# A change to a kernel

A Trainium2 kernel in raw Bass. Each change is traced through the code before it is run; then its result is given, and at the end why.

## The inputs

From the reference program:

~~~python
kernel_name = 'mk_seq_preln_d1_jaxref_r4_0dbe1c'
_drawn_inputs = setup_inputs
def setup_inputs(seed: int=0):
    np.random.seed(seed)
    _w = jnp.asarray
    def _L0_attn_setup():
        import jax, jax.numpy as jnp
        import numpy as np
        import math
        D_MODEL = 256
        NUM_HEADS = 16
        HEAD = D_MODEL // NUM_HEADS
        EPS = 1e-05
        def _layernorm(x, w, b):
            mean = jnp.mean(x, axis=-1, keepdims=True)
            var = jnp.var(x, axis=-1, keepdims=True)
            return (x - mean) * w / jnp.sqrt(var + EPS) + b
        key = jax.random.key(seed)
        ks = jax.random.split(key, 5)
        x = jax.random.normal(ks[0], (2, 512, D_MODEL), dtype=jnp.float32)
        wq = jax.random.uniform(ks[1], (NUM_HEADS, D_MODEL, HEAD), dtype=jnp.float32) * 0.02
        wk = jax.random.uniform(ks[2], (NUM_HEADS, D_MODEL, HEAD), dtype=jnp.float32) * 0.02
        wv = jax.random.uniform(ks[3], (NUM_HEADS, D_MODEL, HEAD), dtype=jnp.float32) * 0.02
        wo = jax.random.uniform(ks[4], (D_MODEL, D_MODEL), dtype=jnp.float32) * 0.02
        ln_w = jnp.ones((D_MODEL,), dtype=jnp.float32)
        ln_b = jnp.zeros((D_MODEL,), dtype=jnp.float32)
        return {'x': x, 'ln_w': ln_w, 'ln_b': ln_b, 'wq': wq, 'wk': wk, 'wv': wv, 'wo': wo}
    _L0_attn_in = _L0_attn_setup()
    def _L0_ffn_setup():
        import jax, jax.numpy as jnp
        import numpy as np
        B, T, E, C, H, G = (2, 512, 8, 256, 512, 16)
        key = jax.random.key(seed)
        ks = jax.random.split(key, 7)
        return {'hidden_states': jax.random.normal(ks[0], (B, T, C), jnp.float32), 'w_red': jax.random.normal(ks[1], (C, G), jnp.float32) * 0.02, 'wg': jax.random.normal(ks[2], (E, G), jnp.float32), 'W1': jax.random.normal(ks[3], (E, C, H), jnp.float32) * 0.02, 'b1': jax.random.normal(ks[4], (E, H), jnp.float32) * 0.02, 'W2': jax.random.normal(ks[5], (E, H, C), jnp.float32) * 0.02, 'b2': jax.random.normal(ks[6], (E, C), jnp.float32) * 0.02}
    _L0_ffn_in = _L0_ffn_setup()
    _d = {'L0_attn_x': _L0_attn_in['x'], 'L0_attn_ln_w': _L0_attn_in['ln_w'], 'L0_attn_ln_b': _L0_attn_in['ln_b'], 'L0_attn_wq': _L0_attn_in['wq'], 'L0_attn_wk': _L0_attn_in['wk'], 'L0_attn_wv': _L0_attn_in['wv'], 'L0_attn_wo': _L0_attn_in['wo'], 'L0_ffn_w_red': _L0_ffn_in['w_red'], 'L0_ffn_wg': _L0_ffn_in['wg'], 'L0_ffn_W1': _L0_ffn_in['W1'], 'L0_ffn_b1': _L0_ffn_in['b1'], 'L0_ffn_W2': _L0_ffn_in['W2'], 'L0_ffn_b2': _L0_ffn_in['b2']}
    _x0 = _d['L0_attn_x']
    _d['L0_attn_x'] = jax.random.normal(jax.random.fold_in(jax.random.key(seed), 1), (8, 1024, 256), dtype=_x0.dtype)
    del _x0
    return _d
def setup_inputs(seed=0):
    import zlib
    import numpy as np
    out = dict(_drawn_inputs(seed))
    spreads = {'L0_attn_ln_w': (1.0, 0.6), 'L0_attn_ln_b': (0.0, 0.404)}
    factors = {'L0_attn_wq': 8.0,
     'L0_attn_wk': 8.0,
     'L0_attn_wv': 8.0,
     'L0_attn_wo': 8.0,
     'L0_ffn_w_red': 7.83,
     'L0_ffn_wg': 7.818,
     'L0_ffn_W1': 7.767,
     'L0_ffn_b1': 64.0,
     'L0_ffn_W2': 7.547,
     'L0_ffn_b2': 200.0}
    for name, (base, spread) in spreads.items():
        noise = np.random.default_rng([zlib.crc32(name.encode()), seed]).standard_normal(out[name].shape)
        drawn = base * np.exp(spread * noise) if base else spread * noise
        out[name] = jnp.asarray(drawn.astype(out[name].dtype))
    for name, factor in factors.items():
        out[name] = (out[name] * factor).astype(out[name].dtype)
    return out
~~~

## The kernel

This version passes the check below. Parts that the changes do not touch are left out, as marked.

~~~python
from contextlib import ExitStack
import concourse.bass as bass
from concourse import mybir
P = 128
F32 = mybir.dt.float32
BF16 = mybir.dt.bfloat16
I32 = mybir.dt.int32
U32 = mybir.dt.uint32
ALU = mybir.AluOpType
ACT = mybir.ActivationFunctionType
X = mybir.AxisListType.X
B, S, D = 8, 1024, 256
H, HD = 16, 16
NTOK = B * S
DK = D // P
E, FF, RED = 8, 512, 16
FK = FF // P
EPS = 1e-5
CH = 512
CT = CH // P
NCH = NTOK // CH
PARTS = 3
GH = 4
GROUPS = B * H // GH
PAIRS = GROUPS // 2
# ... lines 26 to 28 left out
KROWS = 6 * HD
MROWS = KROWS + PARTS
MASK = -1e30
REGION = NTOK + P
ROWW = D + 4
TILES = NTOK // P + E
NOWHERE = NTOK + P
def lin(i, u, n, k, q=0):
    return i * (n * k) + (u * k + q)
def wait(eng, sem, value):
    if isinstance(value, int) and value <= 0:
        return
    eng.wait_ge(sem, value)
def wait_alone(eng, sem, value, passed):
    wait(eng, sem, value)
    if not isinstance(value, int):
        eng.sem_inc(passed, 1)
def build(nc, x, ln_w, ln_b, wq, wk, wv, wo, w_red, wg, W1, b1, W2, b2, out):
# ... lines 47 to 49 left out
    xz_dram = nc.dram_tensor("xz_dram", (NCH, CH, D), F32, kind="Internal").ap()
    attn_dram = nc.dram_tensor("attn_dram", (PAIRS, S, P), F32, kind="Internal").ap()
    dealt = nc.dram_tensor("dealt", (E * REGION + P, ROWW), F32, kind="Internal").ap()
    with ExitStack() as ctx:
        def sb(name, shape, dt=F32):
            return ctx.enter_context(nc.sbuf_tensor(name, shape, dt))
        def sem(name):
            return ctx.enter_context(nc.semaphore(name))
        psum = ctx.enter_context(nc.psum_tensor("psum", [P, 8, 512], F32))
        c = dict(
            ident=sb("ident", [P, P]), identb=sb("identb", [P, P], BF16),
# ... lines 61 to 75 left out
        mlp(nc, psum, c["ident"], s_weights, w1, w2, b1s, b2s, tile_row, tile_expert, dealt, out)
def projections(nc, psum, c, s_wo, x, ln_w, ln_b, wq, wk, wv, wo, w_red, wg,
                qparts, kparts, vrows, xz_dram):
    with ExitStack() as ctx:
        def sb(name, shape, dt=F32):
            return ctx.enter_context(nc.sbuf_tensor(name, shape, dt))
        def sem(name):
            return ctx.enter_context(nc.semaphore(name))
        ident, identb, mask, below, ones = c["ident"], c["identb"], c["mask"], c["below"], c["ones"]
        lnw, lnb, minus_half = c["lnw"], c["lnb"], c["minus_half"]
# ... lines 86 to 89 left out
        xz = sb("xz", [P, 2, CT, D])
# ... lines 91 to 94 left out
        stats = sb("stats", [P, CT, 6])
        mv = sb("mv", [P, 2, 2, CT, 2])
        ve = sb("ve", [P, 2, 2, CT])
# ... lines 98 to 108 left out
        var_ready, rstd_ready, ve_ready = sem("var_ready"), sem("rstd_ready"), sem("ve_ready")
        stats_ready, z_ready, yn_ready = sem("stats_ready"), sem("z_ready"), sem("yn_ready")
# ... lines 111 to 119 left out
        N2 = NCH // 2
# ... lines 121 to 125 left out
            def chunk(i, u, last=False):
                wait(sp, xz_ready, lin(i, u, 2, 1, 1))
                sp.dma_start(xz_dram[bass.ds(lin(i, u, 2, 1), 1)].rearrange("o (t p) d -> p (o t) d", p=P),
                             xz[:, u]).then_inc(xz_out[u], 16)
                if not last:
                    load_x(i + 1, u)
                for m in range(4):
                    wait(sp, part3, lin(i, u, 2, 4, m + 1))
                    dst = (qparts if m < 2 else kparts)[:, bass.ds(i + (m % 2) * B, 1), :, u * CH:(u + 1) * CH]
                    sp.dma_start(dst.rearrange("a o p n -> p (o a) n"), parts[:, u, m]).then_inc(parts_out[u], 16)
                wait(sp, v_copied, lin(i, u, 2, 2, 2))
                for half in range(2):
                    dst = vrows[bass.ds(i + half * B, 1), u * CH:(u + 1) * CH]
                    sp.dma_start(dst.rearrange("o (t p) n -> p (o t) n", p=P),
                                 vsb[:, u, :, half * 8:half * 8 + 8, :].rearrange("p t h w -> p t (h w)")
                                 ).then_inc(v_out[u], 16)
# ... lines 142 to 176 left out
            def chunk(i, u):
                for norm in range(2):
                    wait_alone(pool, var_ready, lin(i, u, 2, 2, norm + 1), passed)
                    pool.tensor_scalar(ve[:, u, norm], mv[:, u, norm, :, 1], EPS, None, ALU.add).then_inc(ve_ready, 1)
                    wait(pool, ve_ready, lin(i, u, 2, 2, norm + 1))
                    pool.tensor_tensor(rstd[:, u, norm], ve[:, u, norm], minus_half[:, :], ALU.pow).then_inc(rstd_ready, 1)
                wait(pool, xz_out[u], lin(i, 0, 1, 16))
                wait(pool, z_ready, lin(i, u, 2, 1, 1))
                pool.tensor_tensor(xz[:, u], xt[:, u], z[:, u], ALU.add).then_inc(xz_ready, 1)
# ... lines 186 to 209 left out
            dve.tensor_copy(c["wr"][:, :, :], psum[:, 2, 0:DK * E].rearrange("p (k e) -> p k e", k=DK)
                            ).then_inc(s_rc, 1)
# ... lines 212 to 309 left out
        def _(pe):
# ... lines 311 to 316 left out
            last.then_inc(s_rp, 1)
# ... lines 318 to 320 left out
            last.then_inc(s_rp, 1)
            pe.wait_ge(s_rc, 7)
            def turn(i, u):
                wait(pe, yn_ready, lin(i, u, 2, 1, 1))
                wait(pe, yT_ready, lin(i, u, 2, 1))
                for k in range(DK):
                    for t in range(CT):
                        last = pe.transpose(psum[:, 6 + k, t * P:(t + 1) * P], yn[:, u, t, k * P:(k + 1) * P],
                                            ident[:, :])
                last.then_inc(turned, 1)
            def project(i, u):
                wait(pe, yT_ready, lin(i, u, 2, 1, 1))
                for m in range(4):
                    wait(pe, rest_ready, lin(i, u, 2, 4, m - 3))
                    for k in range(DK):
                        last = pe.matmul(psum[:, m], wqkv[:, m // 2, k, (m % 2) * P:(m % 2 + 1) * P],
                                         yT[:, u, k], start=(k == 0), stop=(k == DK - 1))
                    last.then_inc(qk_ready, 1)
                for t in range(CT):
                    if t % 2 == 0:
                        wait(pe, v_copied, lin(i, u, 2, 2, t // 2 - 1))
                    for k in range(DK):
                        last = pe.matmul(psum[:, 4 + t // 2, (t % 2) * D:(t % 2 + 1) * D],
                                         yT[:, u, k, t * P:(t + 1) * P], wqkv[:, 2, k],
                                         start=(k == 0), stop=(k == DK - 1))
                    if t % 2:
                        last.then_inc(v_ready, 1)
# ... lines 348 to 351 left out
            with pe.Fori(1, N2) as i:
# ... lines 353 to 355 left out
                turn(i, 1)
            project(N2 - 1, 1)
# ... lines 358 to 373 stand in the diff
    with ExitStack() as ctx:
        def sb(name, shape, dt=F32):
            return ctx.enter_context(nc.sbuf_tensor(name, shape, dt))
        def sem(name):
            return ctx.enter_context(nc.semaphore(name))
        ident, identb, mask = c["ident"], c["identb"], c["mask"]
        qst = sb("qst", [P, GU, 2, GH, CH], BF16)
        kst = sb("kst", [P, GU, GH, S], BF16)
        vst = sb("vst", [P, 2, ST, GH * VW])
        pT = sb("pT", [P, 3, GH, CH])
# ... lines 384 to 394 left out
        filled, drained = sem("filled"), sem("drained")
        m_split, m_chain = sem("m_split"), sem("m_chain")
        st_ready, exp_done, masked, pv_done = sem("st_ready"), sem("exp_done"), sem("masked"), sem("pv_done")
# ... lines 398 to 410 stand in the diff
                group(0, g)
            with eng.Fori(1, NG - 1) as i:
                for g in range(GU):
                    group(i, g)
            for g in range(GU):
                group(NG - 1, g, last=(g == GU - 1))
        @block.sync
        def _(sp):
            def load_stack(i, g):
                i, g = i + g // GU, g % GU
                pair, h0 = lin(i, g // 2, 2, 1), (g % 2) * GH * HD
                heads = slice(h0, h0 + GH * HD)
                row = 0
                for part, times in Q_ROWS:
                    for k in range(times):
                        for half in range(2):
                            src = qparts[part, bass.ds(pair, 1), heads, half * CH:(half + 1) * CH].rearrange(
                                "o (h e) n -> e (o h) n", e=HD)
                            sp.dma_start(qst[row + k * HD:row + (k + 1) * HD, g, half], src).then_inc(stack_in[g], 16)
                        src = kparts[k, bass.ds(pair, 1), heads].rearrange("o (h e) n -> e (o h) n", e=HD)
                        sp.dma_start(kst[row + k * HD:row + (k + 1) * HD, g], src).then_inc(stack_in[g], 16)
                    row += times * HD
            def load_v(i, g):
                i, g = i + g // GU, g % GU
                src = vrows[bass.ds(lin(i, g // 2, 2, 1), 1), :, (g % 2) * GH * VW:(g % 2 + 1) * GH * VW]
                sp.dma_start(vst[:, g % 2], src.rearrange("o (t p) n -> p (o t) n", p=P)).then_inc(v_in[g % 2], 16)
            def load_max(i, g, half):
                wait(sp, m_split, lin(i, g, GU, 2, half + 1))
                for part in range(PARTS):
                    row = KROWS + part
# ... lines 441 to 447 stand in the diff
                             attn[:, buf]).then_inc(attn_out[buf], 16)
            def group(i, g, last=False):
                wait(sp, pv_done, lin(i, g, GU, NU))
                if not last:
# ... lines 452 to 459 left out
            sp.wait_ge(s_ones, 1)
# ... lines 461 to 466 left out
            for buf in range(2):
                sp.wait_ge(attn_out[buf], 16 * NG)
        @block.gpsimd
        def _(pool):
            passed = sem("pool_passed7")
            pool.memset(kst[96:MROWS], 1.0).then_inc(s_ones, 1)
            def group(i, g, last=False):
                diagonal = 0
# ... lines 475 to 481 stand in the diff
                    diagonal += 1
            over_groups(pool, group)
        @block.scalar
        def _(act):
            def evacuate(i, g, half):
# ... lines 487 to 502 stand in the diff
                          W1.rearrange("e (k p) f -> p e k f", p=P)).then_inc(s_weights, 16)
            act.dma_start(w2[:, :].rearrange("p (e k f) -> p e k f", e=E, k=FK),
# ... lines 505 to 507 left out
            act.dma_start(b2s[:, :], b2.rearrange("(o e) f -> o (e f)", o=1).broadcast_to([P, E * D])
# ... lines 509 to 512 left out
        def _(dve):
            def largest(g, k, buf, count):
                tile, h0, n = ITEMS[k]
                cols = (tile + 1) * P
                wait(dve, filled, count)
# ... lines 518 to 526 left out
                dve.tensor_reduce(dst, src, X, ALU.max, negate=True).then_inc(drained, 1)
            def split_max(i, g, half, buf, count):
                wait(dve, filled, count)
# ... lines 530 to 534 left out
                dve.tensor_tensor(mrest[:, :], turned, p1, ALU.subtract).then_inc(drained, 1)
                wait(dve, drained, count)
                dve.tensor_copy(p2, mrest[:, :]).then_inc(m_chain, 1)
                wait(dve, m_chain, lin(i, g, GU, 4, 2 * half + 2))
                dve.tensor_tensor(p3, mrest[:, :], p2, ALU.subtract).then_inc(m_split, 1)
            def normalise(i, g, half, buf, count):
                wait(dve, filled, count)
# ... lines 542 to 545 left out
                dve.reciprocal(rsum[:, half], src[:, :, :, HD]).then_inc(rsum_ready, 1)
                wait(dve, rsum_ready, lin(i, g, GU, 2, half + 2))
                dst = attn[:, (g4 // 2) % 2, half * CT:(half + 1) * CT, (g4 % 2) * GH * HD:(g4 % 2 + 1) * GH * HD]
                dve.tensor_tensor(dst.rearrange("p t (h d) -> p t h d", h=GH), src[:, :, :, 0:HD],
                                  rsum[:, half].rearrange("p t (h o) -> p t h o", o=1).broadcast_to([P, CT, GH, HD]),
                                  ALU.mult).then_inc(drained, 1)
            def drain(i, g, entry, buf, count):
                if entry in ("m0", "m1"):
                    split_max(i, g, int(entry[1]), buf, count)
                elif entry in ("o0", "o1"):
                    normalise(i, g, int(entry[1]), buf, count)
                else:
# ... lines 558 to 569 stand in the diff
            over_groups(dve, group)
            normalise(NG - 1, GU - 1, 1, END % 2, at(NG - 1, GU - 1, END - len(FIRST)))
        @block.tensor
        def _(pe):
            def first_pass(g, k, buf):
                tile, h0, n = ITEMS[k]
                b = g % GU
                cols = (tile + 1) * P
                buf = psum[:, 2 * buf:2 * buf + 2].rearrange("p b n -> p (b n)")
                for a in range(n):
                    h = h0 + a
                    at0 = a * cols if tile < 2 else a * 512
                    q = qst[0:KROWS, b, tile // CT, h, (tile % CT) * P:(tile % CT + 1) * P]
                    for t0 in range(0, cols, 512):
                        t1 = min(cols, t0 + 512)
                        pe.matmul(buf[:, at0 + t0:at0 + t1], q, kst[0:KROWS, b, h, t0:t1], start=True,
                                  stop=(t1 < cols), skip_group_check=True)
                    mm = pe.matmul(buf[:, at0 + cols - P:at0 + cols], identb[:, :], mask[:, :], start=False,
# ... lines 588 to 600 stand in the diff
                        mm = pe.transpose(psum[:, 2 * buf, t * P:(t + 1) * P], oT[:, int(entry[1]), t * P:(t + 1) * P],
                                          ident[:, :])
# ... lines 603 to 617 stand in the diff
                if n == 0:
                    wait(pe, v_in[g % 2], lin(i, g // 2, 2, 16, 16))
                if j == 0:
                    wait(pe, oT_ready, lin(i, g, GU, 2, half))
# ... lines 622 to 628 stand in the diff
                                   skip_group_check=True)
# ... lines 630 to 646 stand in the diff
            over_groups(pe, group)
            weigh(NG - 1, GU - 1, NU - 1)
            fill(NG - 1, GU - 1, "o1", END % 2, at(NG - 1, GU - 1, END - len(FIRST)))
def routing(nc, psum, c, s_wo, attn_dram, xz_dram, dealt, tile_row, tile_expert):
    with ExitStack() as ctx:
        def sb(name, shape, dt=F32):
            return ctx.enter_context(nc.sbuf_tensor(name, shape, dt))
# ... lines 654 to 663 stand in the diff
        mv = sb("mv_r", [P, 2, CT, 2])
        ve = sb("ve_r", [P, 2, CT])
# ... lines 666 to 668 left out
        expsum = sb("expsum", [P, CT])
        order = sb("order", [P, CT, E])
        first = sb("first", [P, CT, E])
# ... lines 672 to 678 stand in the diff
        slot8 = sb("slot8", [P, E], I32)
# ... lines 680 to 693 left out
        at_in = [sem(f"at_in{u}") for u in range(2)]
        xz_in = [sem(f"xz_in{u}") for u in range(2)]
        s_init = sem("s_init")
        a_turned, aT_ready, wo_ready, x1_ready = sem("a_turned"), sem("aT_ready"), sem("wo_ready"), sem("x1_ready")
        stats_ready, var_ready, rstd_ready, ve_ready = (
            sem("stats_ready2"), sem("var_ready2"), sem("rstd_ready2"), sem("ve_ready2"))
        h_ready, h_turned, hT_ready = sem("h_ready"), sem("h_turned"), sem("hT_ready")
# ... lines 701 to 727 stand in the diff
        @block.gpsimd
        def _(pool):
            passed = sem("pool_passed13")
# ... lines 731 to 745 left out
            pool.memset(nobody[:, :], 0.0).then_inc(s_init, 1)
# ... lines 747 to 837 stand in the diff
                    for before in range(t):
                        pe.matmul(psum[:, 7, t * E:(t + 1) * E], ones[:, :], chosen[:, before], start=False,
                                  stop=True, skip_group_check=True)
                for t in range(CT):
# ... lines 842 to 910 stand in the diff
                dve.tensor_scalar(token[:, :], token[:, :], float(CH), None, ALU.add)
# ... lines 912 to 928 stand in the diff
                done += 1
                ins.then_inc(step, 1)
                dve.wait_ge(step, done)
            dve.wait_ge(slot_ready, NCH)
            dve.tensor_tensor(slot8[:, :], counts[:, :], lane8[:, :], ALU.add).then_inc(s_tail, 1)
# ... lines 934 to 950 left out
def mlp(nc, psum, ident, s_weights, w1, w2, b1s, b2s, tile_row, tile_expert, dealt, out):
    with ExitStack() as ctx:
        def sb(name, shape, dt=F32):
            return ctx.enter_context(nc.sbuf_tensor(name, shape, dt))
        def sem(name):
            return ctx.enter_context(nc.semaphore(name))
        TU = 8
        NT = TILES // TU
        rows = sb("rows_m", [P, TU, ROWW])
        hn = sb("hn_m", [P, 2, D])
        hT = sb("hT_m", [P, 2, DK, P])
# ... lines 962 to 964 left out
        o1 = sb("o1", [P, 2, D])
        orow = sb("orow", [P, TU, D])
        token = sb("token_m", [P, TU, 1], I32)
        row_in = [sem(f"row_in{u}") for u in range(TU)]
        h_ready, h_turned, hT_ready = sem("h_ready3"), sem("h_turned3"), sem("hT_ready3")
# ... lines 970 to 972 left out
        sent = [sem(f"sent_m{u}") for u in range(TU)]
# ... lines 974 to 987 left out
        def _(sp):
            def tile(i, u):
                wait(sp, orow_ready, lin(i, u, TU, 1, 1 - TU))
                row = entry(sp, tile_row, i, u, E * REGION)
                sp.dma_start(rows[:, u], dealt[bass.ds(row, P), :]).then_inc(row_in[u], 16)
            over_tiles(sp, tile)
        @block.gpsimd
        def _(pool):
            passed = sem("pool_passed19")
# ... lines 997 to 1007 left out
            def normed(i, u):
                if beyond(i, u):
                    return
                n, u4 = lin(i, u, TU, 1), u % TU
                wait(dve, row_in[u4], lin(i + u // TU, 0, 1, 16, 16))
                wait(dve, h_turned, n - 1)
                dve.tensor_scalar(hn[:, u % 2], rows[:, u4, 0:D], rows[:, u4, D + 2:D + 3], rows[:, u4, D + 3:D + 4],
                                  ALU.subtract, ALU.mult).then_inc(h_ready, 1)
# ... lines 1016 to 1077 left out
            def turn_h(i, u):
                if beyond(i, u):
                    return
                n = lin(i, u, TU, 1)
                wait(pe, h_ready, n + 1)
                wait(pe, hT_ready, n - 1)
                for k in range(DK):
                    mm = pe.transpose(psum[:, u % 2, k * P:(k + 1) * P], hn[:, u % 2, k * P:(k + 1) * P], ident[:, :])
                mm.then_inc(h_turned, 1)
# ... lines 1087 to 1133 left out
~~~

## The check

Each version is built for the chip and then run in the instruction-level simulator with its race detector on. The run must end, and the outputs must be finite and agree with the reference within bounds. A version can fail by a data race, a semaphore race, a deadlock, NaN or inf, wrong values, a read of memory that it has not written, or a refusal by the build. The simulator fills memory that was never written with NaN and refuses most reads of bytes that still belong to an earlier tile.

## Change 1, to the kernel above

~~~diff
--- before.py
+++ after.py
@@ -358,16 +358,34 @@
 UNITS = [(0, j) for j in range(4)] + [(1, j) for j in range(8)]
 ITEMS = [(0, 0, 4), (1, 0, 4)] + [(i, h, 2) for i in (2, 3) for h in (0, 2)] + [
     (i, h, 1) for i in range(4, 8) for h in range(4)]
-ROTATION = [[20, 21], ["o1", "m1"], [], [], [0, 1, 2], [3, 4, 5], ["o0", 6, 7], [8, 9, 10], [11, 12, "m0"],
-            [13, 14, 15], [16, 17], [18, 19]]
-OWN = 4
-ENTRIES = sum(len(r) for r in ROTATION)
-FIRST = [0, 1, 2, 3, 4, 5, 6, "m0"] + list(range(7, 20))
-assert ENTRIES % 2 == 0
 NU = len(UNITS)
+EVACUATE = 14, 3
 SB = 3
 GU = 4
 NG = GROUPS // GU
+def columns(c, j):
+    return CH - max(0, j - 4 * c) * P
+STEPS = []
+for _n, _unit in enumerate(UNITS):
+    _heads = {4: [1] * 4, 3: [1] * 4, 2: [2, 1, 1] if _n < 4 else [2, 2], 1: [4]}[columns(*_unit) // P]
+    STEPS += [(_n, sum(_heads[:_k]), _nh) for _k, _nh in enumerate(_heads)]
+NS = len(STEPS)
+assert NS % SB == 0
+def steps_to(n):
+    return len([1 for step in STEPS if step[0] <= n])
+WEIGH = [steps_to(n) - 1 for n in range(NU)]
+ROTATION = {0: [20], 2: [21], 5: ["o1"], 7: ["m1"],
+            11: [0], 12: [1], 13: [2], 15: [3], 16: [4], 17: [5], 19: ["o0"], 20: [6], 21: ["m0"], 22: [7],
+            23: [8], 24: [9], 25: [10], 26: [11], 27: [12], 29: [13], 30: [14], 31: [15], 33: [16], 34: [17],
+            36: [18], 37: [19]}
+ORDER = [(s, e) for s in sorted(ROTATION) for e in ROTATION[s]]
+NAMES = [e for _, e in ORDER]
+ENTRIES = len(ORDER)
+OWN = NAMES.index(0)
+FIRST = [e for e in NAMES[OWN:] if e != "o0"]
+assert ENTRIES % 2 == 0
+for _m, _items in (("m0", range(6)), ("m1", range(6, 22))):
+    assert all((NAMES.index(_m) - OWN) % ENTRIES >= (NAMES.index(_k) - OWN) % ENTRIES + 2 for _k in _items)
 def columns(c, j):
     return CH - max(0, j - 4 * c) * P
 def attention(nc, psum, c, qparts, kparts, vrows, attn_dram, experts, resident, s_weights):
@@ -398,13 +416,11 @@
         oT_ready, rsum_ready = sem("oT_ready"), sem("rsum_ready")
         def at(i, g, pos):
             return lin(i, g, GU, ENTRIES, len(FIRST) + pos + 1)
-        def owner(n, entry):
+        def owner(entry):
             if entry == "o1":
                 return -1
-            return 0 if entry == "o0" or n < OWN else 1
-        END = len(FIRST) + len([e for n, r in enumerate(ROTATION) for e in r if owner(n, e) < 1])
-        def position(entry):
-            return sum(ROTATION, []).index(entry)
+            return 0 if entry == "o0" or NAMES.index(entry) < OWN else 1
+        END = len(FIRST) + len([e for e in NAMES if owner(e) < 1])
         block = ctx.enter_context(nc.Block())
         def over_groups(eng, group):
             for g in range(GU):
@@ -441,7 +457,7 @@
                     sp.dma_start(qst[row:row + 1, g % GU, half].rearrange("o h (t n) -> o (h t) n", n=P),
                                  mparts[:, half, part]).then_inc(m_in[half], 16)
             def store(i, g, count=None):
-                wait(sp, drained, at(i, g, position("o1")) if count is None else count)
+                wait(sp, drained, at(i, g, NAMES.index("o1")) if count is None else count)
                 pair = lin(i, g // 2, 2, 1, -1)
                 buf = (g // 2 + 1) % 2
                 sp.dma_start(attn_dram[bass.ds(pair, 1)].rearrange("o (t p) n -> p (o t) n", p=P),
@@ -475,7 +491,7 @@
                 for n, (half, j) in enumerate(UNITS):
                     if j < 4 * half:
                         continue
-                    wait_alone(pool, exp_done, lin(i, g, GU, NU * GH, (n + 1) * GH), passed)
+                    wait_alone(pool, exp_done, lin(i, g, GU, NS, steps_to(n)), passed)
                     part = pT[:, n % 3, :, 0:P]
                     pool.affine_select(out=part, in_=part, compare_op=ALU.is_ge, fill=0.0, base=0,
                                        pattern=[[0, GH], [1, P]], channel_multiplier=-1).then_inc(masked, 1)
@@ -487,16 +503,17 @@
                 wait(act, pv_done, lin(i, g, GU, NU, 4 + 8 * half))
                 act.activation(oT[:, half], psum[:, 7], ACT.Copy).then_inc(oT_ready, 1)
             def group(i, g, last=False):
-                for n, (half, j) in enumerate(UNITS):
-                    cols = columns(half, j)
-                    wait(act, pv_done, lin(i, g, GU, NU, n - 2))
-                    for h in range(GH):
-                        wait(act, st_ready, lin(i, g, GU, NU * GH, n * GH + h + 1))
-                        act.activation(pT[:, n % 3, h, 0:cols], psum[:, 4 + (n * GH + h) % SB, 0:cols], ACT.Exp,
-                                       scale=HD ** -0.5).then_inc(exp_done, 1)
-                    if n == 0 and not (isinstance(i, int) and i * GU + g == 0):
+                for s, (n, h0, nh) in enumerate(STEPS):
+                    cols = columns(*UNITS[n])
+                    if h0 == 0:
+                        wait(act, pv_done, lin(i, g, GU, NU, n - 2))
+                    wait(act, st_ready, lin(i, g, GU, NS, s + 1))
+                    act.activation(pT[:, n % 3, h0:h0 + nh, 0:cols],
+                                   psum[:, 4 + s % SB, 0:nh * cols].rearrange("p (h n) -> p h n", h=nh), ACT.Exp,
+                                   scale=HD ** -0.5).then_inc(exp_done, 1)
+                    if s == EVACUATE[1] and not (isinstance(i, int) and i * GU + g == 0):
                         evacuate(i, g - 1, 1)
-                    if n == 4:
+                    if s == EVACUATE[0]:
                         evacuate(i, g, 0)
             (W1, b1, W2, b2), (w1, b1s, w2, b2s) = experts, resident
             act.dma_start(w1[:, :].rearrange("p (e k f) -> p e k f", e=E, k=DK),
@@ -558,12 +575,10 @@
                     largest(g, entry, buf, count)
             def group(i, g, last=False):
                 pos = 0
-                for n in range(NU):
-                    for entry in ROTATION[n]:
-                        ahead = owner(n, entry)
-                        if not (last and ahead > 0):
-                            drain(i, g + ahead, entry, (len(FIRST) + pos) % 2, at(i, g, pos))
-                            pos += 1
+                for entry in NAMES:
+                    if not (last and owner(entry) > 0):
+                        drain(i, g + owner(entry), entry, (len(FIRST) + pos) % 2, at(i, g, pos))
+                        pos += 1
             dve.memset(oT[:, 1], 1.0).then_inc(s_oT, 1)
             for pos, entry in enumerate(FIRST):
                 drain(0, 0, entry, pos % 2, pos + 1)
@@ -588,13 +603,12 @@
                                    stop=True, skip_group_check=True)
                 return mm
             def fill(i, g, entry, buf, count):
-                small = entry in ("m0", "m1")
                 if entry == 0:
                     wait(pe, stack_in[g % GU], lin(i + g // GU, 0, 1, 18 * 16, 18 * 16))
                 if entry in ("o0", "o1"):
                     wait(pe, oT_ready, lin(i, g, GU, 2, int(entry[1]) + 1))
                 wait(pe, drained, count - 2)
-                if small:
+                if entry in ("m0", "m1"):
                     mm = pe.transpose(psum[0:GH * CT, 2 * buf, 0:P], mneg[:, g % 2, int(entry[1])], ident[:, :])
                 elif entry in ("o0", "o1"):
                     for t in range(CT):
@@ -603,15 +617,18 @@
                 else:
                     mm = first_pass(g, entry, buf)
                 mm.then_inc(filled, 1)
-            def scores(i, g, n, h):
+            def scores(i, g, s):
+                n, h0, nh = STEPS[s]
                 half, j = UNITS[n]
                 cols = columns(half, j)
-                if j == 0 and h == 0:
+                if j == 0 and h0 == 0:
                     wait(pe, m_in[half], lin(i, g, GU, 16 * PARTS, 16 * PARTS))
-                wait(pe, exp_done, lin(i, g, GU, NU * GH, n * GH + h + 1 - SB))
-                pe.matmul(psum[:, 4 + (n * GH + h) % SB, 0:cols], kst[0:MROWS, g, h, j * P:(j + 1) * P],
-                          qst[0:MROWS, g, half, h, CH - cols:CH],
-                          start=True, stop=True).then_inc(st_ready, 1)
+                wait(pe, exp_done, lin(i, g, GU, NS, s + 1 - SB))
+                for a in range(nh):
+                    mm = pe.matmul(psum[:, 4 + s % SB, a * cols:(a + 1) * cols],
+                                   kst[0:MROWS, g, h0 + a, j * P:(j + 1) * P],
+                                   qst[0:MROWS, g, half, h0 + a, CH - cols:CH], start=True, stop=True)
+                mm.then_inc(st_ready, 1)
             def weigh(i, g, n):
                 half, j = UNITS[n]
                 cols = columns(half, j)
@@ -622,7 +639,7 @@
                 if j >= 4 * half:
                     wait(pe, masked, lin(i, g, GU, 8, j + 1))
                 else:
-                    wait(pe, exp_done, lin(i, g, GU, NU * GH, (n + 1) * GH))
+                    wait(pe, exp_done, lin(i, g, GU, NS, steps_to(n)))
                 for h in range(GH):
                     mm = pe.matmul(psum[32 * h:32 * h + 32, 7, CH - cols:CH], vst[:, g % 2, j, h * VW:(h + 1) * VW],
                                    pT[:, n % 3, h, 0:cols], start=(j == 0), stop=(j == 4 * half + 3),
@@ -630,17 +647,18 @@
                 mm.then_inc(pv_done, 1)
             def group(i, g, last=False):
                 pos = 0
-                for n in range(NU):
-                    left = [e for e in ROTATION[n] if not (last and owner(n, e) > 0)]
-                    for h in range(GH):
-                        scores(i, g, n, h)
-                        if h < len(left):
-                            fill(i, g + owner(n, left[h]), left[h], (len(FIRST) + pos) % 2, at(i, g, pos))
+                for s in range(NS):
+                    scores(i, g, s)
+                    for entry in ROTATION.get(s, []):
+                        if not (last and owner(entry) > 0):
+                            fill(i, g + owner(entry), entry, (len(FIRST) + pos) % 2, at(i, g, pos))
                             pos += 1
-                    if n > 0:
-                        weigh(i, g, n - 1)
-                    elif not (isinstance(i, int) and i * GU + g == 0):
-                        weigh(i, g - 1, NU - 1)
+                    if s in WEIGH:
+                        n = WEIGH.index(s)
+                        if n > 0:
+                            weigh(i, g, n - 1)
+                        elif not (isinstance(i, int) and i * GU + g == 0):
+                            weigh(i, g - 1, NU - 1)
             pe.wait_ge(s_oT, 1)
             for pos, entry in enumerate(FIRST):
                 fill(0, 0, entry, pos % 2, pos + 1)
@@ -654,10 +672,11 @@
         def sem(name):
             return ctx.enter_context(nc.semaphore(name))
         ident, below, ones, counts = c["ident"], c["below"], c["ones"], c["counts"]
+        RU = 4
         at = sb("at", [P, 2, 2, CT, P])
         xz = sb("xz_r", [P, 2, CT, D])
         aT = sb("aT", [P, 2, DK, CH])
-        rows = sb("rows", [P, 2, CT, ROWW])
+        rows = sb("rows", [P, RU, CT, ROWW])
         hn = sb("hn", [P, 2, CT, D])
         hT = sb("hT", [P, 2, DK, CH])
         stats = sb("stats_r", [P, CT, 6])
@@ -672,7 +691,7 @@
         best = sb("best", [P, CT])
         chosen = sb("chosen", [P, CT, E], BF16)
         place = sb("place", [P, CT, E])
-        slot = sb("slot", [P, 2, CT], I32)
+        slot = sb("slot", [P, RU, CT], I32)
         token = sb("token", [P, CT])
         nobody = sb("nobody", [P, ROWW])
         lane8 = sb("lane8", [P, E])
@@ -701,27 +720,37 @@
         logits_ready, shifted_ready, exp_ready = sem("logits_ready"), sem("shifted_ready"), sem("exp_ready")
         chosen_ready, rank_ready, slot_ready = sem("chosen_ready"), sem("rank_ready"), sem("slot_ready")
         step = sem("step")
-        sent = [sem(f"sent{u}") for u in range(2)]
+        sent = [sem(f"sent{u}") for u in range(RU)]
         s_tail, s_nobody, s_pad = sem("s_tail"), sem("s_nobody"), sem("s_pad")
         block = ctx.enter_context(nc.Block())
-        N2 = NCH // 2
+        NR = NCH // RU
+        def over_rounds(eng, one):
+            for u in range(RU):
+                one(0, u)
+            with eng.Fori(1, NR - 1) as i:
+                for u in range(RU):
+                    one(i, u)
+            for u in range(RU + 2):
+                one(NR - 1, u)
+        def absent(i, u):
+            return isinstance(i, int) and not 0 <= i * RU + u < NCH
         @block.sync
         def _(sp):
             def load(i, u):
+                n, part = lin(i, u // 2, RU // 2, 1), u % 2
                 for half in range(2):
-                    sp.dma_start(at[:, u, half], attn_dram[bass.ds(i + half * B, 1), u * CH:(u + 1) * CH].rearrange(
-                        "o (t p) n -> p (o t) n", p=P)).then_inc(at_in[u], 16)
-                sp.dma_start(xz[:, u], xz_dram[bass.ds(lin(i, u, 2, 1), 1)].rearrange("o (t p) d -> p (o t) d", p=P)
-                             ).then_inc(xz_in[u], 16)
+                    sp.dma_start(at[:, part, half], attn_dram[bass.ds(n + half * B, 1), part * CH:(part + 1) * CH
+                                                              ].rearrange("o (t p) n -> p (o t) n", p=P)
+                                 ).then_inc(at_in[part], 16)
+                sp.dma_start(xz[:, part], xz_dram[bass.ds(lin(i, u, RU, 1), 1)].rearrange("o (t p) d -> p (o t) d", p=P)
+                             ).then_inc(xz_in[part], 16)
             def chunk(i, u):
-                wait(sp, a_turned, lin(i, u, 2, 1, -1))
-                wait(sp, x1_ready, lin(i, u, 2, 1, -1))
+                if absent(i, u):
+                    return
+                wait(sp, a_turned, lin(i, u, RU, 1, -1))
+                wait(sp, x1_ready, lin(i, u, RU, 1, -1))
                 load(i, u)
-            for u in range(2):
-                chunk(0, u)
-            with sp.Fori(1, N2) as i:
-                for u in range(2):
-                    chunk(i, u)
+            over_rounds(sp, chunk)
             sp.wait_ge(s_init, 10)
             sp.dma_start(dealt[E * REGION:E * REGION + P, :], nobody[:, :]).then_inc(s_nobody, 16)
             sp.wait_ge(s_nobody, 16)
@@ -747,91 +776,107 @@
             pool.wait_ge(s_init, 9)
             pool.memset(nobody[:, D + 1:D + 2], float(NOWHERE)).then_inc(s_init, 1)
             def deviation(i, u):
-                wait_alone(pool, var_ready, lin(i, u, 2, 1, 1), passed)
-                pool.tensor_scalar(ve[:, u], mv[:, u, :, 1], EPS, None, ALU.add).then_inc(ve_ready, 1)
-                wait(pool, ve_ready, lin(i, u, 2, 1, 1))
-                pool.tensor_tensor(rows[:, u, :, D + 3], ve[:, u], c["minus_half"][:, :], ALU.pow).then_inc(rstd_ready, 1)
+                if absent(i, u):
+                    return
+                wait_alone(pool, var_ready, lin(i, u, RU, 1, 1), passed)
+                pool.tensor_scalar(ve[:, u % 2], mv[:, u % 2, :, 1], EPS, None, ALU.add).then_inc(ve_ready, 1)
+                wait(pool, ve_ready, lin(i, u, RU, 1, 1))
+                pool.tensor_tensor(rows[:, u % RU, :, D + 3], ve[:, u % 2], c["minus_half"][:, :], ALU.pow
+                                   ).then_inc(rstd_ready, 1)
             def deal(i, u):
-                wait_alone(pool, slot_ready, lin(i, u, 2, 1, 1), passed)
+                if absent(i, u):
+                    return
+                wait_alone(pool, slot_ready, lin(i, u, RU, 1, 1), passed)
                 for t in range(CT):
                     pool.indirect_dma_start(
-                        out=dealt[:, :], out_offset=bass.IndirectOffsetOnAxis(ap=slot[:, u, t:t + 1].bitcast(U32), axis=0),
-                        in_=rows[:, u, t], in_offset=None).then_inc(sent[u], 16)
-            deviation(0, 0)
-            deviation(0, 1)
-            deal(0, 0)
-            with pool.Fori(1, N2) as i:
-                deviation(i, 0)
-                deal(i - 1, 1)
-                deviation(i, 1)
-                deal(i, 0)
-            deal(N2 - 1, 1)
+                        out=dealt[:, :],
+                        out_offset=bass.IndirectOffsetOnAxis(ap=slot[:, u % RU, t:t + 1].bitcast(U32), axis=0),
+                        in_=rows[:, u % RU, t], in_offset=None).then_inc(sent[u % RU], 16)
+            def one(i, u):
+                deviation(i, u)
+                deal(i, u - 2)
+            over_rounds(pool, one)
             pool.wait_ge(s_tail, 1)
             for e in range(E):
                 pool.indirect_dma_start(
                     out=dealt[:, :], out_offset=bass.IndirectOffsetOnAxis(ap=slot8[:, e:e + 1].bitcast(U32), axis=0),
                     in_=nobody[:, :], in_offset=None).then_inc(s_pad, 16)
-            for u in range(2):
-                pool.wait_ge(sent[u], 16 * CT * N2)
+            for u in range(RU):
+                pool.wait_ge(sent[u], 16 * CT * NR)
             pool.wait_ge(s_pad, 16 * E)
         @block.scalar
         def _(act):
             def turn_attention(i, u):
-                wait(act, a_turned, lin(i, u, 2, 1, 1))
-                act.activation(aT[:, u], psum[:, 0:2], ACT.Copy).then_inc(aT_ready, 1)
+                if absent(i, u):
+                    return
+                wait(act, a_turned, lin(i, u, RU, 1, 1))
+                wait(act, wo_ready, lin(i, u, RU, 1, -1))
+                act.activation(aT[:, u % 2], psum[:, 0:2], ACT.Copy).then_inc(aT_ready, 1)
             def turn_h(i, u):
-                wait(act, h_turned, lin(i, u, 2, 1, 1))
-                act.activation(hT[:, u], psum[:, 4:6], ACT.Copy).then_inc(hT_ready, 1)
+                if absent(i, u):
+                    return
+                wait(act, h_turned, lin(i, u, RU, 1, 1))
+                wait(act, logits_ready, lin(i, u, RU, 1, -1))
+                act.activation(hT[:, u % 2], psum[:, 4:6], ACT.Copy).then_inc(hT_ready, 1)
             def gate(i, u):
-                wait(act, shifted_ready, lin(i, u, 2, 1, 1))
+                if absent(i, u):
+                    return
+                wait(act, shifted_ready, lin(i, u, RU, 1, 1))
                 act.activation(exps[:, :, :], shifted[:, :, :], ACT.Exp).then_inc(exp_ready, 1)
+            def one(i, u):
+                gate(i, u - 2)
+                turn_h(i, u - 1)
+                turn_attention(i, u + 1)
             turn_attention(0, 0)
-            turn_attention(0, 1)
-            turn_h(0, 0)
-            gate(0, 0)
-            with act.Fori(1, N2) as i:
-                turn_attention(i, 0)
-                turn_h(i - 1, 1)
-                gate(i - 1, 1)
-                turn_attention(i, 1)
-                turn_h(i, 0)
-                gate(i, 0)
-            turn_h(N2 - 1, 1)
-            gate(N2 - 1, 1)
+            over_rounds(act, one)
         @block.tensor
         def _(pe):
             pe.wait_ge(s_wo, 16)
-            def attended(i, u):
-                wait(pe, at_in[u], lin(i, 0, 1, 32, 32))
-                wait(pe, aT_ready, lin(i, u, 2, 1))
+            def turn_attention(i, u):
+                if absent(i, u):
+                    return
+                wait(pe, at_in[u % 2], lin(i, u // 2, RU // 2, 32, 32))
+                wait(pe, aT_ready, lin(i, u, RU, 1))
                 for k in range(DK):
                     for t in range(CT):
-                        mm = pe.transpose(psum[:, k, t * P:(t + 1) * P], at[:, u, k, t], ident[:, :])
+                        mm = pe.transpose(psum[:, k, t * P:(t + 1) * P], at[:, u % 2, k, t], ident[:, :])
                 mm.then_inc(a_turned, 1)
-                wait(pe, aT_ready, lin(i, u, 2, 1, 1))
-                wait(pe, x1_ready, lin(i, u, 2, 1))
+            def times_wo(i, u):
+                if absent(i, u):
+                    return
+                wait(pe, aT_ready, lin(i, u, RU, 1, 1))
+                wait(pe, x1_ready, lin(i, u, RU, 1))
                 for t in range(CT):
                     for k in range(DK):
-                        mm = pe.matmul(psum[:, 2 + t // 2, (t % 2) * D:(t % 2 + 1) * D], aT[:, u, k, t * P:(t + 1) * P],
-                                       c["wo"][:, k], start=(k == 0), stop=(k == DK - 1))
+                        mm = pe.matmul(psum[:, 2 + t // 2, (t % 2) * D:(t % 2 + 1) * D],
+                                       aT[:, u % 2, k, t * P:(t + 1) * P], c["wo"][:, k],
+                                       start=(k == 0), stop=(k == DK - 1))
                 mm.then_inc(wo_ready, 1)
-            def router(i, u):
-                wait(pe, h_ready, lin(i, u, 2, 1, 1))
-                wait(pe, hT_ready, lin(i, u, 2, 1))
+            def turn_h(i, u):
+                if absent(i, u):
+                    return
+                wait(pe, h_ready, lin(i, u, RU, 1, 1))
+                wait(pe, hT_ready, lin(i, u, RU, 1))
                 for k in range(DK):
                     for t in range(CT):
-                        mm = pe.transpose(psum[:, 4 + k, t * P:(t + 1) * P], hn[:, u, t, k * P:(k + 1) * P], ident[:, :])
+                        mm = pe.transpose(psum[:, 4 + k, t * P:(t + 1) * P], hn[:, u % 2, t, k * P:(k + 1) * P],
+                                          ident[:, :])
                 mm.then_inc(h_turned, 1)
-                wait(pe, hT_ready, lin(i, u, 2, 1, 1))
-                wait(pe, shifted_ready, lin(i, u, 2, 1))
+            def logits(i, u):
+                if absent(i, u):
+                    return
+                wait(pe, hT_ready, lin(i, u, RU, 1, 1))
+                wait(pe, shifted_ready, lin(i, u, RU, 1))
                 for t in range(CT):
                     for k in range(DK):
-                        mm = pe.matmul(psum[:, 6, t * E:(t + 1) * E], hT[:, u, k, t * P:(t + 1) * P], c["wr"][:, k],
+                        mm = pe.matmul(psum[:, 6, t * E:(t + 1) * E], hT[:, u % 2, k, t * P:(t + 1) * P], c["wr"][:, k],
                                        start=(k == 0), stop=(k == DK - 1))
                 mm.then_inc(logits_ready, 1)
             def rank(i, u):
-                wait(pe, chosen_ready, lin(i, u, 2, 1, 1))
-                wait(pe, slot_ready, lin(i, u, 2, 1))
+                if absent(i, u):
+                    return
+                wait(pe, chosen_ready, lin(i, u, RU, 1, 1))
+                wait(pe, slot_ready, lin(i, u, RU, 1))
                 flat = chosen[:, :, :].rearrange("p t e -> p (t e)")
                 pe.matmul(psum[:, 7, 0:CT * E], below[:, :], flat, start=True, stop=False, skip_group_check=True)
                 for t in range(1, CT):
@@ -842,69 +887,77 @@
                     mm = pe.matmul(psum[:, 7, CT * E:CT * E + E], ones[:, :], chosen[:, t], start=False,
                                    stop=(t == CT - 1), skip_group_check=True)
                 mm.then_inc(rank_ready, 1)
-            attended(0, 0)
-            attended(0, 1)
-            router(0, 0)
-            rank(0, 0)
-            with pe.Fori(1, N2) as i:
-                attended(i, 0)
-                router(i - 1, 1)
-                rank(i - 1, 1)
-                attended(i, 1)
-                router(i, 0)
-                rank(i, 0)
-            router(N2 - 1, 1)
-            rank(N2 - 1, 1)
+            def one(i, u):
+                times_wo(i, u)
+                rank(i, u - 2)
+                turn_h(i, u - 1)
+                turn_attention(i, u + 1)
+                logits(i, u - 1)
+            turn_attention(0, 0)
+            over_rounds(pe, one)
         @block.vector
         def _(dve):
             passed = sem("dve_passed16")
             dve.wait_ge(s_init, 10)
             def normed(i, u):
-                wait(dve, wo_ready, lin(i, u, 2, 1, 1))
-                wait(dve, xz_in[u], lin(i, 0, 1, 16, 16))
-                wait(dve, sent[u], lin(i, 0, 1, 16 * CT))
-                dve.tensor_tensor(rows[:, u, :, 0:D], psum[:, 2:4].rearrange("p b (t d) -> p (b t) d", d=D), xz[:, u],
+                if absent(i, u):
+                    return
+                own = rows[:, u % RU]
+                wait(dve, wo_ready, lin(i, u, RU, 1, 1))
+                wait(dve, xz_in[u % 2], lin(i, u // 2, RU // 2, 16, 16))
+                wait(dve, sent[u % RU], lin(i, 0, 1, 16 * CT))
+                dve.tensor_tensor(own[:, :, 0:D], psum[:, 2:4].rearrange("p b (t d) -> p (b t) d", d=D), xz[:, u % 2],
                                   ALU.add).then_inc(x1_ready, 1)
-                wait(dve, x1_ready, lin(i, u, 2, 1, 1))
+                wait(dve, x1_ready, lin(i, u, RU, 1, 1))
                 for t in range(CT):
-                    last = dve.bn_stats(stats[:, t], rows[:, u, t, 0:D])
+                    last = dve.bn_stats(stats[:, t], own[:, t, 0:D])
                 last.then_inc(stats_ready, 1)
-                wait_alone(dve, stats_ready, lin(i, u, 2, 1, 1), passed)
+                wait_alone(dve, stats_ready, lin(i, u, RU, 1, 1), passed)
                 for t in range(CT):
-                    last = dve.bn_aggr(mv[:, u, t], stats[:, t])
+                    last = dve.bn_aggr(mv[:, u % 2, t], stats[:, t])
                 last.then_inc(var_ready, 1)
-                wait(dve, var_ready, lin(i, u, 2, 1, 1))
-                dve.tensor_copy(rows[:, u, :, D + 2], mv[:, u, :, 0])
-                wait(dve, rstd_ready, lin(i, u, 2, 1, 1))
+                wait(dve, var_ready, lin(i, u, RU, 1, 1))
+                dve.tensor_copy(own[:, :, D + 2], mv[:, u % 2, :, 0])
+                wait(dve, rstd_ready, lin(i, u, RU, 1, 1))
+                wait(dve, h_turned, lin(i, u, RU, 1, -1))
                 for t in range(CT):
-                    last = dve.tensor_scalar(hn[:, u, t], rows[:, u, t, 0:D], mv[:, u, t, 0:1],
-                                             rows[:, u, t, D + 3:D + 4], ALU.subtract, ALU.mult)
+                    last = dve.tensor_scalar(hn[:, u % 2, t], own[:, t, 0:D], mv[:, u % 2, t, 0:1],
+                                             own[:, t, D + 3:D + 4], ALU.subtract, ALU.mult)
                 last.then_inc(h_ready, 1)
-            STEPS = 7
-            def choose(i, u):
-                n = 0
+            BEFORE, STEPS = 3, 7
+            def stepwise(i, u, n):
                 def then(ins):
                     nonlocal n
                     n += 1
                     ins.then_inc(step, 1)
-                    wait(dve, step, lin(i, u, 2, STEPS, n))
+                    wait(dve, step, lin(i, u, RU, STEPS, n))
+                return then
+            def choose(i, u):
+                if absent(i, u):
+                    return
+                then = stepwise(i, u, 0)
                 logits = psum[:, 6, 0:CT * E].rearrange("p (t e) -> p t e", e=E)
                 def wide(a):
                     return a.rearrange("p (t o) -> p t o", o=1).broadcast_to([P, CT, E])
-                wait(dve, logits_ready, lin(i, u, 2, 1, 1))
+                wait(dve, logits_ready, lin(i, u, RU, 1, 1))
                 then(dve.tensor_reduce(lmax[:, :], logits, X, ALU.max))
                 dve.tensor_tensor(shifted[:, :, :], logits, wide(lmax[:, :]), ALU.subtract).then_inc(shifted_ready, 1)
-                wait(dve, shifted_ready, lin(i, u, 2, 1, 1))
+                wait(dve, shifted_ready, lin(i, u, RU, 1, 1))
                 then(dve.scalar_tensor_tensor(out=first[:, :, :], in0=shifted[:, :, :], scalar=0.0, in1=order[:, :, :],
                                               op0=ALU.is_equal, op1=ALU.mult))
                 then(dve.tensor_reduce(best[:, :], first[:, :, :], X, ALU.max))
                 dve.tensor_tensor(chosen[:, :, :], first[:, :, :], wide(best[:, :]), ALU.is_equal
                                   ).then_inc(chosen_ready, 1)
-                wait(dve, exp_ready, lin(i, u, 2, 1, 1))
+            def deal_out(i, u):
+                if absent(i, u):
+                    return
+                then = stepwise(i, u, BEFORE)
+                own = rows[:, u % RU]
+                wait(dve, exp_ready, lin(i, u, RU, 1, 1))
                 then(dve.tensor_reduce(expsum[:, :], exps[:, :, :], X, ALU.add))
-                dve.reciprocal(rows[:, u, :, D], expsum[:, :])
-                dve.tensor_copy(rows[:, u, :, D + 1], token[:, :])
-                wait(dve, rank_ready, lin(i, u, 2, 1, 1))
+                dve.reciprocal(own[:, :, D], expsum[:, :])
+                dve.tensor_copy(own[:, :, D + 1], token[:, :])
+                wait(dve, rank_ready, lin(i, u, RU, 1, 1))
                 then(dve.tensor_tensor(place[:, :, :], psum[:, 7, 0:CT * E].rearrange("p (t e) -> p t e", e=E),
                                        counts[:, :].rearrange("p (o e) -> p o e", o=1).broadcast_to([P, CT, E]),
                                        ALU.add))
@@ -912,17 +965,12 @@
                 then(dve.tensor_tensor(first[:, :, :], place[:, :, :], chosen[:, :, :], ALU.mult))
                 dve.tensor_tensor(counts[:, :], psum[:, 7, CT * E:CT * E + E], counts[:, :], ALU.add)
                 then(dve.tensor_reduce(best[:, :], first[:, :, :], X, ALU.add))
-                dve.tensor_copy(slot[:, u], best[:, :]).then_inc(slot_ready, 1)
-                assert n == STEPS
-            normed(0, 0)
-            normed(0, 1)
-            choose(0, 0)
-            with dve.Fori(1, N2) as i:
-                normed(i, 0)
-                choose(i - 1, 1)
-                normed(i, 1)
-                choose(i, 0)
-            choose(N2 - 1, 1)
+                dve.tensor_copy(slot[:, u % RU], best[:, :]).then_inc(slot_ready, 1)
+            def one(i, u):
+                choose(i, u - 2)
+                normed(i, u)
+                deal_out(i, u - 2)
+            over_rounds(dve, one)
             done = STEPS * NCH
             def then(ins):
                 nonlocal done
~~~

### Trace

1. The hunks in order.
 - Module constants: STEPS, NS, WEIGH, a new ROTATION, NAMES, OWN, FIRST, two asserts.
 - Attention helpers: `owner`, `END`, the store count.
 - Pool mask and ACT exp: `exp_done` counted in steps, PSUM banks 4 to 6, `pT`, evacuations moved.
 - DVE and PE: `drain`, `fill`, `scores`, `weigh` and the `group` loops.
 - Routing: RU = 4, with `rows`, `slot` and `sent` four deep.
 - Routing schedules of SP, Pool, ACT, PE and DVE rewritten around `over_rounds` and `absent`; `choose` split in two.

2. Constants. Unit columns are 512, 384, 256, 128, then 512 five times, 384, 256, 128. Steps per unit are 4,4,3,1,4,4,4,4,4,4,2,1, so NS = 39, and 39 % 3 = 0. WEIGH = 3,7,10,11,15,19,23,27,31,35,37,38. NAMES is 20,21,o1,m1,0..5,o0,6,m0,7..19: ENTRIES = 26, OWN = 4, FIRST has 21 names. END = 21 + 5 (20, 21, o1, m1, o0) = 26, so the final o1 uses buffer 0 and position 5, which is what the last group's `pos` reaches.

3. Asserts. For m0: (12-4) = 8, and item 5 gives 5+2 = 7, which holds. For m1: (3-4)%26 = 25, and item 21 gives 23+2 = 25, which holds. `fill` waits `drained` to count-2, so every maximum that a transpose of `mneg` reads has been drained. In FIRST, m0 is position 7 and item 5 is position 5: also enough.

4. Are scores banks overwritten too early? Step s writes bank 4+s%3 after `exp_done` reaches s+1-3, which is step s-3, the bank's last reader. Since 39 is a multiple of 3, this holds over groups. A step of two heads by 256 or four by 128 fills 512 fp32, one bank. Each matmul there has start=True, which by the Trainium skill's PSUM page clears written bits over the bank but not data; nothing accumulates, so the first head survives. The ACT output `h0:h0+nh, 0:cols` and the rearranged input are both [P, nh, cols].

5. `pT` reuse. ACT waits at `h0 == 0` for pv_done n-2, so unit n-3 has been weighed. Can PE supply it? Unit 3 (s=11) needs weigh(0), issued at s=7. Unit 4 (s=12) needs weigh(1), at s=10. Unit 5 (s=16) needs weigh(2), at s=11. Unit 10 (s=36) needs weigh(7), at s=31. Unit 11 (s=38) needs weigh(8), at s=35. Unit 0 of the next group needs weigh(9), at s=37. PE reaches each; of the exponentials, scores(s) asks only for exponential s-3.

6. Do the evacuations cycle? After exp step 14 ACT waits pv_done 4, from weigh(3) at PE s=15; scores(15) needs 13 exponentials, already made. scores(17) then waits for exp 15, after the evacuation. weigh(4) at s=19 and fill o0 at s=19 both wait `oT_ready`, met. After exp step 3 ACT waits for weigh(g-1, 11), issued at PE s=3; scores(3) needs one exponential. Fill o1 at s=5 and weigh(0) at s=7 follow. No cycle, and bank 7 is not restarted before `oT_ready`.

7. Maxima. m1 is filled at s=7 and needed by `m_in[1]` at s=12; weigh(g-1,11) at s=3 releases SP's pv_done wait first. m0 of g+1 moves earlier but stays after o0 and m1(g), so the order of `m_split` and `m_chain` increments stands. The middle of SP's `group` and the head of `split_max` are left out. Pool's mask waits `steps_to(n)`, the whole unit; `masked` still counts 8 per group.

8. Routing coverage. NCH = 16, NR = 4: round 0, rounds 1 and 2 in the loop, then u = 0..5 in round 3. `absent` drops indices below 0 and above 15. Turn_attention runs 0, then c+1 up to 15; turn_h and logits reach 15 at u=4; gate, rank, choose, deal_out and deal at u=5. In the loop u-2 = -2 gives 4i-2 with slot 2, correct.

9. Loads. For c=4, n=2 and part=0; PE waits (from round 0, u=4) for 2·32+32 = 96, three loads of 32. SP waits a_turned and x1_ready to c-1, so chunk c-2 has left both `at` and `xz`. The same waits separate successive fills of `at_in` and `xz_in`.

10. Could the routing engines deadlock at iteration c? PE times_wo(c) needs aT(c), from ACT's iteration c-1, and x1(c-1). rank(c-2) needs choose(c-2), the first work of DVE, which needs logits(c-2) from PE's iteration c-1. That needed ACT turn_h(c-2), behind gate(c-3), fed by DVE's iteration c-1. DVE normed(c) needs wo(c), and Pool deviation(c), which stands behind deal(c-3), released by deal_out(c-3). deal_out(c-2) needs gate and rank of c-2, neither behind deal_out(c-2) itself. ACT turn_attention(c+1) meets PE's in the same iteration. No cycle.

11. Buffers two deep now used out of lockstep: `aT` is guarded by wo_ready ≥ c-1, `hT` by logits_ready ≥ c'-1, `hn` by h_turned ≥ c-1. Each names chunk two back exactly. `mv` and `ve` are guarded by DVE's rstd_ready wait. PSUM 0-1, 2-3, 4-5, 6 and 7 wait aT_ready, x1_ready, hT_ready, shifted_ready and slot_ready of the chunk before.

12. `rows` and `slot`: chunk 4i+u waits sent[u] ≥ 64i, four DMAs of 16 per earlier round, and this is the complete sum, so the DMA page's warning about shared partial counts does not bite. Pool's D+3 write follows var_ready, hence follows that wait. The slot write is later still on DVE. The last wait, 16·4·4 = 256, matches four uses of each slot.

13. Single buffers. choose has 3 `then` calls, deal_out 4 (expsum, place, first, best): 7 = STEPS, beginning at BEFORE = 3. normed between them does not touch `step`, `first`, `chosen` or `shifted`. `chosen` is rewritten after DVE waited rank_ready, `exps` after the next shifted_ready. `counts` and `token` writes precede step increments that DVE waits for. The local name STEPS shadows the module list only inside the DVE block.

14. Space grows by 2·4·260·4 = 8320 bytes for `rows` and 32 for `slot`. The printed large routing tiles come to roughly 65 KiB; nothing suggests pressure.

15. Weighing: every wait that was moved has a matching producer. The riskiest new access is the rewrite of `rows[:, u % RU]` while scatters from earlier chunks fly, closed by `wait(dve, sent[u % RU], lin(i, 0, 1, 16 * CT))`; next is the packed scores bank, closed by `exp_done` at s+1-SB. The forecast is a pass, with residual doubt in the unprinted SP group lines.

Verdict before the run: it passes the check (chance of passing: 88 in 100).

### Result

The version passed the check.

## Why change 1 passed

A near version deadlocked:

~~~text
DeadlockException: Deadlock detected!
simulate(): machine quiescent with 17 timeline(s) still parked — deadlock:
  core 0 I-8619: parked on SemWait { wait: SyncWait { sync_type: semaphore, id: 180, ant_name: Some("slot_ready"), wait_mode: sem_ge_imm, wait_value: Some(15), wait_reg: None }, receive_overhead_ns: 8 }
  core 0 I-8750: parked on SemWait { wait: SyncWait { sync_type: semaphore, id: 164, ant_name: Some("a_turned"), wait_mode: sem_ge_reg, wait_value: None, wait_reg: Some("Activation_tmp_8747") }, receive_overhead_ns: 4 }
[cut]
~~~

From that version to this one:

~~~diff
--- before.py
+++ after.py
@@ -728,9 +728,9 @@
             for u in range(RU):
                 one(0, u)
-            with eng.Fori(1, NR) as i:
+            with eng.Fori(1, NR - 1) as i:
                 for u in range(RU):
                     one(i, u)
-            for u in range(2):
-                one(NR, u)
+            for u in range(RU + 2):
+                one(NR - 1, u)
         def absent(i, u):
             return isinstance(i, int) and not 0 <= i * RU + u < NCH
~~~

The riskiest place is the end of `over_rounds`. `absent` drops a chunk only when `i` is a Python int, and in this kernel's `Fori` it is a loop register, so a look-ahead call inside this loop is not dropped. `with eng.Fori(1, NR - 1) as i:` ends at round 2, whose farthest call, `turn_attention(i, u + 1)` at `u = 3`, is chunk 12 and exists. Round 3 is unrolled with `range(RU + 2)`, where `absent` drops chunks 16 and above and the calls for chunks 14 and 15 still run.

The near version looped to round 3. There, `u = 3` asks for chunk 16. ACT waits `a_turned` ≥ 17 through a register, as I-8750 shows by semaphore and wait mode; the value is inferred. PE's matching call waits `at_in[0]` ≥ 288, but eight loads give 256. That call precedes `logits(i, u - 1)` for chunk 14, so `choose` for that chunk starves and its `slot_ready` never comes. I-8619, the immediate wait for 15, is likely Pool's `deal` of chunk 14, called as `(NR, -2)`. PE's park is not in the cut message, so it is derived.

The rule comes from the code: `isinstance(i, int)` cannot test a loop register. Elsewhere each chunk's buffers are closed by counted waits, such as `sent[u % RU]` for `rows`.

On a chip. No chip run of this version is shown, and a pass in the simulator leaves that open.

The trace in hindsight. The forecast was right. Step 8 decided it: it ran the rounds by hand and found every chunk from 0 to 15 covered, though it did not name the register limit of `absent`.
Step 6 is false: "scores(17) then waits for exp 15, after the evacuation". Its wait is count 15, met by step 14, which is issued before the evacuation; `scores(18)` is the first to need an exponential after it. No cycle follows, since weigh(3) is issued at s=15.
Step 14 is false: "roughly 65 KiB". `at`, `xz`, `aT`, `hn`, `hT` at 8 KiB each and `rows` at 16.25 KiB make 56.25 KiB.
Steps 7 and 15 left SP's group lines open, and step 14 lacked a full total; the pass settles both for the simulator and build.

To carry over. When a software-pipelined schedule relies on a guard that tests only Python integers, work out the farthest look-ahead chunk in the last register-loop round and check that it exists. Then check that the unrolled tail covers every chunk still owed.
